# A change to a kernel

A Trainium2 kernel in Tile. Each change is traced through the code before it is run; then its result is given, and at the end why.

## The inputs

From the reference program:

~~~python
kernel_name = 'mk_conv_preact_d4_conv_nchw128_4a3cc7'
~~~

The reference program's inputs, by name, type and shape:

~~~text
x: float32 [8, 128, 64, 64]
L0_conv_conv_w: float32 [64, 64, 3, 3]
L0_conv_conv_b: float32 [64]
L0_conv_expand_w: float32 [64, 128]
L0_conv_concat_w: float32 [128, 64]
L0_conv_concat_b: float32 [64]
L0_conv_ln_g: float32 [64]
L0_conv_ln_b: float32 [64]
L0_conv_in_w: float32 [64, 256]
L0_conv_in_b: float32 [256]
L0_conv_conv1d_w: float32 [3, 128]
L0_conv_conv1d_b: float32 [128]
L0_conv_xproj_w: float32 [128, 36]
L0_conv_dt_w: float32 [4, 128]
L0_conv_dt_b: float32 [128]
L0_conv_A_log: float32 [128, 16]
L0_conv_D_ssm: float32 [128]
L0_conv_out_w: float32 [128, 64]
L0_conv_out_b: float32 [64]
L1_conv_w_down: float32 [128, 128, 9]
L1_conv_w_up: float32 [128, 128, 9]
L1_conv_w_right: float32 [128, 128, 9]
L1_conv_w_left: float32 [128, 128, 9]
L2_conv_w1: float32 [128, 128, 5, 1]
L2_conv_w3: float32 [128, 1, 3, 1]
L2_conv_w4: float32 [128, 3, 1, 8]
L3_conv_offset_w: float32 [27, 128, 3, 3]
L3_conv_offset_b: float32 [27]
L3_conv_dcn_w: float32 [128, 128, 3, 3]
L3_conv_dcn_b: float32 [128]
L3_conv_gamma: float32 [128]
L3_conv_beta: float32 [128]
~~~

## The kernel

This version passes the check below. Parts that the changes do not touch are left out, as marked.

~~~python
from contextlib import ExitStack
import numpy as np
import concourse.bass as bass
import concourse.tile as tile
from concourse import mybir
from concourse._compat import with_exitstack
from concourse.masks import make_identity
F32 = mybir.dt.float32
I32 = mybir.dt.int32
AF = mybir.ActivationFunctionType
ALU = mybir.AluOpType
PSUM = bass.MemoryType.PSUM
DRAM = bass.MemoryType.DRAM
P = 128
B, C, H, W = 8, 128, 64, 64
HW = H * W
NB2 = B // 2
GC, D, DI, N, R, KC = 64, 64, 128, 16, 4, 3
T = 512
TR = T // W
NCH = HW // T
KK = 9
SIDE = H + 3
SX = W + 4
NT = HW // P
@with_exitstack
def conv_preact_kernel(ctx: ExitStack, tc: tile.TileContext, a: dict, out: bass.AP):
# ... lines 28 to 30 left out
    const = ctx.enter_context(tc.tile_pool(name="const", bufs=1))
    dram = ctx.enter_context(tc.tile_pool(name="dram", bufs=1, space=DRAM))
    ident = const.tile([P, P], F32, name="ident")
    make_identity(nc, ident)
    gmat = const.tile([P, P], F32, name="gmat")
    nc.gpsimd.memset(gmat, 0.25)
    gview = gmat.rearrange("p (g q) -> p g q", q=4)
    nc.gpsimd.affine_select(
        out=gview, in_=gview, pattern=[[-4, 32], [0, 4]], compare_op=ALU.is_ge,
# ... lines 40 to 45 left out
    eps = const.tile([P, 1], F32, name="eps")
    nc.gpsimd.memset(eps, 1e-5)
    x1d = [dram.tile([C, HW], F32, name=f"x1d{b}") for b in range(B)]
    x2d = [dram.tile([C, HW], F32, name=f"x2d{b}") for b in range(B)]
    od = [dram.tile([C, HW], F32, name=f"od{b}") for b in range(B)]
    x3d = [dram.tile([C, HW], F32, name=f"x3d{b}") for b in range(B)]
    tables = [dram.tile([SIDE * SX, 2 * C], F32, name=f"table{b}") for b in range(B)]
    mid = [dram.tile([P // 2, T], F32, name=f"bcd{i}") for i in range(2)], [
        [[dram.tile([DI, T], F32, name=f"{n}d{i}{h}") for n in ("dt", "u")] for h in range(2)] for i in range(2)
    ]
    norm1 = const.tile([P, B, 2], F32, name="norm1")
    A, Z = range(NB2), range(NB2, B)
    norm2 = const.tile([P, B, 2], F32, name="norm2")
    st = const.tile([P, B * NCH, 6], F32, name="bn_st")
    xp = ctx.enter_context(tc.tile_pool(name="x", bufs=1))
    w1 = ctx.enter_context(tc.tile_pool(name="l1", bufs=2))
    X = xp.tile([P, HW, NB2], F32, name="X")
    layer0(tc, a, ident, gmat, x_in, x1d, mid, norm1, Layer1First(tc, a, w1, x1d, norm1, X))
    with tc.tile_pool(name="l2w", bufs=1) as wp, tc.tile_pool(name="l2", bufs=2) as w2, tc.tile_pool(
        name="l3", bufs=2
    ) as w3, tc.tile_pool(name="l12ps", bufs=1, space=PSUM) as p2, tc.tile_pool(
        name="l3ps", bufs=2, space=PSUM
    ) as p3, tc.tile_pool(name="l3pr", bufs=1, space=PSUM) as pr, tc.manual_schedule():
        bank = p2.tile([P, T], F32, name="ps_l1")
        ps_l1 = bank[:, 0 : W * NB2].rearrange("p (w b) -> p w b", b=NB2)
        add = lambda tiles, ahead, b: residual(
            tc, w1, tiles, ahead, bank, gmat, eps, x1d, x2d, X, [(i, b[i]) for i in range(NB2)], norm2
        )
        first = add(lambda: w3.tile([P, Layer3.G3 * 4 * C], F32, tag="got", name="x_got", bufs=6), 4, A)
        for _ in range(NCH):
            next(first)
        two = Layer2(tc, a, ident, gmat, eps, x2d, x3d, tables, norm2, wp, w2, p2)
        three = Layer3(tc, a, ident, tables, od, st, wp, w3, p3, pr, X.rearrange("p n b -> p (n b)"))
        N = two.TICKS
        plans = {}
        for b in range(B):
            for when, what in two.plan(b).items():
                plans.setdefault(b * N + when, []).extend(what)
        ahead = []
        def spread(thread, steps, first, last):
            ahead.append((thread, steps, first, last))
        spread(first, 3 * NCH, 0, 12)
        for i in range(NB2):
            spread(load_x(tc, w1, x1d, norm1, X, i, Z[i]), NCH + 1, 4 * i, 4 * i + 4)
        n_l1 = 4 * (H - 1)
        L1A, L1Z = 18, NB2 * N - 22
        early = N - L1A
        L1R = L1Z + 40
        spread(add(lambda: w1.tile([P, T], F32, name="x1", bufs=3), 1, Z), NB2 * NCH, L1Z, L1R)
        step = propagate(tc, a, w1, ps_l1, X)
        next(step)
        kept = {}
        spread(two.keep(three.KEEP, kept), three.KEEP * NCH, B * N + 8, B * N + 72)
        taken = {}
        for n in range(min(plans), (B + 1) * N):
            b, i = n // N - 1, n % N
            if n < N:
                l1 = n >= L1A
            else:
                l1 = [(min(m, L1Z) - N) * (n_l1 - early) // (L1Z - N) for m in (n, n + 1)]
                l1 = l1[1] - l1[0]
            if l1:
                next(step)
            if b >= 0:
                three.tick(b, i, two.done, 1, n >= L1R)
            if l1:
                next(step)
            for f in plans.pop(n, ()):
                f()
            for k, (thread, steps, first, last) in enumerate(ahead):
                while first <= n and taken.get(k, 0) < -(-steps * min(n + 1 - first, last - first) // (last - first)):
                    taken[k] = taken.get(k, 0) + 1
                    next(thread)
        while three.late:
            three.tick()
        finish(tc, a, eps, od, x3d, y_out, st, const, kept, three.kept, X.rearrange("p n b -> p (n b)"))
def layer0(tc, a, ident, gmat, x_in, x1d, mid, norm1, layer1):
    nc = tc.nc
    bcd, dtu = mid
    CH = 2 * T
    CR = CH // W
    NCK = HW // CH
    with ExitStack() as ctx:
        wp = ctx.enter_context(tc.tile_pool(name="l0w", bufs=1))
        w2 = ctx.enter_context(tc.tile_pool(name="l0", bufs=2))
        pu = ctx.enter_context(tc.tile_pool(name="l0u", bufs=1, space=PSUM))
        pb = ctx.enter_context(tc.tile_pool(name="l0b", bufs=2, space=PSUM))
        py = ctx.enter_context(tc.tile_pool(name="l0y", bufs=1, space=PSUM))
        pl = ctx.enter_context(tc.tile_pool(name="l01", bufs=1, space=PSUM))
        pg = ctx.enter_context(tc.tile_pool(name="l0g", bufs=2, space=PSUM))
        def load(name, shape, *parts):
            t = wp.tile(shape, F32, name=name)
            for sl, src in parts:
                nc.sync.dma_start(t[sl], src)
            return t
        ALL, LO, HI = slice(0, P), slice(0, 64), slice(64, P)
        both = lambda src: ((LO, src), (HI, src))
        expand_t = load("expand_t", [P, D], (ALL, a["expand_t"]))
        concat_w = load("concat_w", [P, D], (ALL, a["concat_w"]))
# ... lines 145 to 153 left out
        c1_rows = w2.tile([P, KC * DI], F32, tag="xz", name="c1_rows", bufs=1)
# ... lines 155 to 163 left out
        with tc.manual_schedule():
            nc.scalar.preload_act_table_set("exp_and_others")
            nc.vector.tensor_add(out_b, out_b, concat_b)
            eps = wp.tile([P, 1], F32, name="eps0")
            nc.gpsimd.memset(eps, 1e-5)
            def ps_g(name):
                return pg.tile([P, T], F32, tag="g", name=name)
            avg = wp.tile([P, P], F32, name="avg")
# ... lines 172 to 176 left out
            ec = wp.tile([D, D], F32, name="ec")
            nc.vector.tensor_copy(ec, ps[LO, 0:D])
            row = wp.tile([D, 1], F32, name="row")
            nc.vector.reduce_sum(row, ec, axis=mybir.AxisListType.X)
            nc.vector.tensor_scalar_mul(row, row, -1.0 / D)
            ecc = wp.tile([D, D], F32, name="ecc")
# ... lines 183 to 185 left out
            cbc = wp.tile([P, 1], F32, name="cbc")
# ... lines 187 to 194 left out
            w_k = wp.tile([P, KC, DI], F32, name="w_k")
# ... lines 196 to 198 left out
            b_xc = wp.tile([DI, KC], F32, name="b_xc")
            nc.vector.tensor_copy(b_xc[:, 0:1], c1_w[:, 2:3])
            for i in (1, 2):
                nc.vector.tensor_add(b_xc[:, i : i + 1], b_xc[:, i - 1 : i], c1_w[:, 2 - i : 3 - i])
            nc.vector.tensor_scalar(b_xc, b_xc, in_b[:, 0:1], c1_b, ALU.mult, ALU.add)
            ps = ps_g("ps_dt")
            nc.tensor.matmul(ps[:, 0:DI], lhsT=xdt_t, rhs=dt_w, start=True, stop=True)
            w_dt = wp.tile([DI, DI], F32, name="w_dt")
# ... lines 207 to 209 left out
            m_y = wp.tile([P, 4, 32], F32, name="m_y")
# ... lines 211 to 216 left out
            def norm_product(mv, gm, name):
                ps = ps_g("ps_gn")
                nc.tensor.matmul(ps[:, 0:1], lhsT=gmat, rhs=mv[:, 0:1], start=True, stop=True)
                nc.vector.tensor_copy(gm, ps[:, 0:1])
                dm = w2.tile([P, 3], F32, name=f"{name}_dm")
                nc.vector.tensor_sub(dm[:, 0:1], mv[:, 0:1], gm)
                nc.vector.scalar_tensor_tensor(
                    dm[:, 1:2], dm[:, 0:1], dm[:, 0:1], mv[:, 1:2], ALU.mult, ALU.add
                )
                ps = ps_g("ps_gv")
                nc.tensor.matmul(ps[:, 0:1], lhsT=gmat, rhs=dm[:, 1:2], start=True, stop=True)
                nc.vector.tensor_copy(dm[:, 2:3], ps[:, 0:1])
                return dm[:, 2:3]
            total = B * NCK
            norm0 = {}
            S = {}
            events = {}
            variances = []
            def logs(halves):
                for e, ln in halves:
                    nc.scalar.activation(ln, e, AF.Ln, bias=1.0)
                for v, _ in variances:
                    nc.scalar.activation(v, v, AF.Ln, bias=eps)
                nc.scalar.preload_act_table_set("exp_and_others")
                for v, rs in variances:
                    nc.scalar.activation(rs, v, AF.Exp, scale=-0.5)
                variances.clear()
            def at(when, what):
                events.setdefault(when, []).append(what)
            def plan_stats(b, t0):
                st = w2.tile([P, 8, 6], F32, name="st0")
                def part(i):
                    xs = w2.tile([P, T], F32, name="x_st", bufs=3)
                    nc.sync.dma_start(xs, x_in[b][:, i * T : (i + 1) * T])
                    at_next = lambda: nc.vector.bn_stats(st[:, i, :], xs)
                    return at_next
                def done():
                    mv = w2.tile([P, 2], F32, name="mv0")
                    nc.vector.bn_aggr(mv, st.rearrange("p a s -> p (a s)"))
                    gm = w2.tile([P, 1], F32, name="gm0")
                    rs = w2.tile([P, 1], F32, name="rs0")
                    variances.append((norm_product(mv, gm, "n0"), rs))
                    norm0[b] = gm, rs
                for i in range(8):
                    box = {}
                    at(t0 + 2 * i, lambda i=i, box=box: box.update(f=part(i)))
                    at(t0 + 2 * i + 3, lambda box=box: box["f"]())
                at(t0 + 20, done)
            def plan_chunk(c):
                b, g = c // NCK, c % NCK
                r0 = g * CR
                t0 = 16 * c
                s = S[c] = {}
                lo, hi = max(0, r0 - 1), min(H, r0 + CR + 1)
                first = lo - (r0 - 1)
                n_rows = hi - lo
                def load_x():
                    s["xr"] = w2.tile([P, CR + 2, W], F32, name="xr", bufs=1)
                    nc.sync.dma_start(
                        s["xr"][:, first : first + n_rows, :], x_in[b].rearrange("p (r w) -> p r w", w=W)[:, lo:hi, :]
                    )
                def normalize():
                    gm, rs = norm0[b]
                    s["xn"] = w2.tile([P, CR + 2, W], F32, name="xn", bufs=3)
                    sl = slice(first, first + n_rows)
                    nc.vector.tensor_scalar(s["xn"][:, sl, :], s["xr"][:, sl, :], gm, rs, ALU.subtract, ALU.mult)
                def half_x(h, rows=LO):
                    return s["xn"][rows, 1 + 8 * h : 9 + 8 * h, :].rearrange("p r w -> p (r w)")
                def t_product():
                    ps = ps_g("ps_t")
                    for h, sl in enumerate((LO, HI)):
                        nc.tensor.matmul(ps[sl, :], lhsT=ecc, rhs=half_x(h), start=True, stop=True)
                    s["tc"] = w2.tile([P, T], F32, name="tcen", bufs=1)
                    s["sq"] = w2.tile([P, T], F32, name="sq", bufs=1)
                    nc.scalar.activation(s["sq"], ps, AF.Square, bias=cbc)
                    nc.scalar.activation(s["tc"], ps, AF.Identity, bias=cbc)
                def t_var():
                    ps = ps_g("ps_var")
                    nc.tensor.matmul(ps, lhsT=avg, rhs=s["sq"], start=True, stop=True)
                    nc.scalar.copy(s["sq"], ps)
                    variances.append((s["sq"], s["sq"]))
                def t_norm():
                    q = s["q"] = w2.tile([P, KC - 1 + T], F32, name="q")
                    if g == 0:
                        nc.gpsimd.memset(q[LO, 0 : KC - 1], 0.0)
                    nc.gpsimd.tensor_mul(q[:, KC - 1 :], s["tc"], s["sq"])
                def t_edge():
                    q = s["q"]
                    if g:
                        nc.scalar.copy(q[LO, 0 : KC - 1], S[c - 1]["q"][HI, T:])
                    nc.scalar.copy(q[HI, 0 : KC - 1], q[LO, T:])
                def xs_product():
                    s["xz"] = w2.tile([DI, 6, T], F32, name="xz", bufs=1)
# ... lines 310 to 316 left out
                    for h, ps in enumerate(pss):
                        edge = KC - 1 if g == 0 and h == 0 else 0
                        x = s["xz"][:, h]
                        nc.scalar.activation(x[:, edge:], ps[:, edge:], AF.Identity, bias=b_xc[:, 2:3])
                        for i in range(edge):
                            nc.scalar.activation(
                                x[:, i : i + 1], ps[:, i : i + 1], AF.Identity, bias=b_xc[:, i : i + 1]
                            )
                def z_product():
                    pss = [ps_g("ps_z") for _ in range(2)]
                    for ps, sl in zip(pss, (LO, HI)):
                        nc.tensor.matmul(ps, lhsT=in_w[sl, DI:], rhs=s["q"][sl, KC - 1 :], start=True, stop=True)
                    for h, ps in enumerate(pss):
                        nc.scalar.activation(s["xz"][:, 2 + h], ps, AF.Identity, bias=in_b[:, 1:2])
                def silu():
                    act = w2.tile([DI, 4, T], F32, name="act")
                    nc.scalar.activation(act, s["xz"][:, 0:4], AF.Silu)
                    nc.scalar.preload_act_table_set("exp_and_others")
                    s["xc"], s["zs"] = act[:, 0:2], act[:, 2:4]
                def v_product(h):
                    if h == 0:
                        s["e"], s["rv"], s["w"] = (s["xz"][:, 2 * i : 2 * i + 2] for i in range(3))
                    ps = ps_g("ps_v")
                    nc.tensor.matmul(ps, lhsT=w_dt, rhs=s["xc"][:, h], start=True, stop=True)
                    nc.scalar.activation(s["e"][:, h], ps, AF.Abs, bias=dt_b)
                    nc.scalar.activation(s["rv"][:, h], ps, AF.Relu, bias=dt_b)
                def v_exp():
                    nc.scalar.activation(s["e"], s["e"], AF.Exp, scale=-1.0)
                def v_round():
                    nc.vector.tensor_scalar(s["w"], s["e"], 1.0, 1.0, ALU.add, ALU.subtract)
                def v_rest():
                    nc.gpsimd.tensor_sub(s["w"], s["e"], s["w"])
                def v_log():
                    logs([(s["e"], s["e"])])
                def v_sum(h):
                    w, dt = s["w"][:, h], s["rv"][:, h]
                    nc.gpsimd.tensor_add(w, w, s["e"][:, h])
                    nc.gpsimd.tensor_add(dt, w, dt)
                    nc.gpsimd.tensor_mul(w, dt, s["xc"][:, h])
                def v_store(h):
                    for k, t in enumerate((s["rv"], s["w"])):
                        nc.sync.dma_start(dtu[c % 2][h][k], t[:, h])
                def bc_product():
                    ps = ps_g("ps_bc")
                    for h in range(2):
                        nc.tensor.matmul(
                            ps[32 * h : 32 * h + 32], lhsT=xproj_w[:, R:], rhs=s["xc"][:, h], start=True, stop=True
                        )
                    bc = w2.tile([2 * 2 * N, T], F32, name="bc_n", bufs=1)
                    nc.scalar.copy(bc, ps[0 : 2 * 2 * N])
                    nc.sync.dma_start(bcd[c % 2], bc)
                def bc_spread(h):
                    b_in = s["b_in"] = w2.tile([P, T], F32, tag="tcen", name="b_in", bufs=1)
                    s["C", h] = w2.tile([P, T], F32, name="C")
                    for i, t in enumerate((b_in, s["C", h])):
                        at = 32 * h + N * i
                        nc.sync.dma_start(t, bcd[c % 2][at : at + N, :].unsqueeze(1).to_broadcast([N, 8, T]))
                def b_copy(h):
                    s["B", h] = pb.tile([P, T], F32, name="ps_b")
                    nc.scalar.copy(s["B", h], s["b_in"])
                def y_gate(h):
                    y = s["y", h] = w2.tile([DI, T], F32, name="y")
                    nc.vector.scalar_tensor_tensor(y, s["xc"][:, h], d_ssm, s["ps_y", h], ALU.mult, ALU.add)
                def y_mul(h):
                    y = s["y", h]
                    nc.gpsimd.tensor_mul(y, y, s["zs"][:, h])
                taps = [4] + [k for k in range(9) if k != 4]
                def conv_taps(ks):
                    if 4 in ks:
                        s["ps_c"] = ps_g("ps_c")
                        s["res"] = w2.tile([P, 2, T], F32, name="res", bufs=1)
# ... lines 388 to 399 left out
                    if taps[-1] in ks:
                        for h, sl in enumerate((HI, LO)):
                            nc.scalar.activation(
                                s["res"][HI, h], s["ps_c"][sl], AF.Relu, bias=conv_b[sl]
                            )
                def y_product():
                    ps = ps_g("ps_o")
                    for h, sl in enumerate((LO, HI)):
                        nc.tensor.matmul(ps[sl], lhsT=ec, rhs=half_x(h), start=True, stop=False)
                    for h, sl in enumerate((LO, HI)):
                        nc.tensor.matmul(ps[sl], lhsT=out_w, rhs=s["y", h], start=False, stop=True)
                    for h, sl in enumerate((LO, HI)):
                        nc.scalar.activation(s["res"][LO, h], ps[sl], AF.Relu, bias=out_b[sl])
                def out_load(h):
                    s["xo", h] = w2.tile([P, T], F32, tag="x_st", name="x_o", bufs=3)
                    at = g * CH + h * T
                    nc.sync.dma_start(s["xo", h], x_in[b][:, at : at + T])
                def out_add(h):
                    res = s["res"][:, h]
                    nc.gpsimd.tensor_add(res, res, s["xo", h])
                def out_store(h):
                    at = g * CH + h * T
                    nc.sync.dma_start(x1d[b][:, at : at + T], s["res"][:, h])
                def out_stats():
                    if g == 0:
                        s["st"] = w2.tile([P, 8, 6], F32, name="st1")
                    else:
                        s["st"] = S[c - 1]["st"]
                    for h in range(2):
                        nc.vector.bn_stats(s["st"][:, 2 * g + h, :], s["res"][:, h])
                def out_norm():
                    mv = w2.tile([P, 2], F32, name="mv1")
                    nc.vector.bn_aggr(mv, s["st"].rearrange("p a s -> p (a s)"))
                    variances.append((norm_product(mv, norm1[:, b, 0:1], "n1"), norm1[:, b, 1:2]))
                def also(f, *args):
                    return lambda: f(*args)
                at(t0 - 33, load_x)
                at(t0 - 27, normalize)
                at(t0 - 26, t_product)
# ... lines 439 to 458 left out
                at(t0 - 9, v_rest)
                at(t0 - 8, v_log)
                for i, ks in enumerate((taps[0:3], taps[3:5], taps[5:7], taps[7:9])):
                    at(t0 + 12 + i, also(conv_taps, ks))
                at(t0 + 20, y_product)
                for h in range(2):
                    at(t0 + 18 + h, also(out_load, h))
                    at(t0 + 21 + h, also(out_add, h))
                    at(t0 + 22 + h, also(out_store, h))
                at(t0 + 24, out_stats)
                if g == NCK - 1:
                    at(t0 + 28, out_norm)
            def where(i):
                return i // 16, i // 8 % 2, i // 2 % 4, 2 * (i % 2)
            steps = {}
            def spread(i, k, t):
                c, h, r, j0 = where(i)
                for j in (0, 1):
                    d = 32 * (j0 + j) + 8 * r
                    src = dtu[c % 2][h][k][d : d + 8, :]
                    nc.sync.dma_start(t[:, j], src.unsqueeze(0).to_broadcast([N, 8, T]))
            def step_dt(i):
                steps[i] = {"da": w2.tile([P, 2, T], F32, name="da", bufs=5)}
                spread(i, 0, steps[i]["da"])
            def step_u(i):
                steps[i]["hb"] = w2.tile([P, 2, T], F32, name="hb", bufs=6)
                spread(i, 1, steps[i]["hb"])
            def step_decay(i):
                _, _, r, j0 = where(i)
                da = steps[i]["da"]
                for j in (0, 1):
                    nc.scalar.activation(da[:, j], da[:, j], AF.Exp, scale=a_neg[:, r, j0 + j : j0 + j + 1])
            def step_scan(i):
                c, h, r, j0 = where(i)
                s, st = S[c], steps[i]
                if r == 0 and j0 == 0:
                    s["carry", h] = w2.tile([P, 4, 4], F32, name="carry")
                hb = st["hb"]
                ub = pu.tile([P, 2, T], F32, name="ps_ub")
                nc.vector.tensor_mul(ub, hb, s["B", h].unsqueeze(1).to_broadcast([P, 2, T]))
                for j in (0, 1):
                    if h:
                        start = s["carry", 0][:, r, j0 + j : j0 + j + 1]
                    elif c % NCK:
                        start = S[c - 1]["carry", 1][:, r, j0 + j : j0 + j + 1]
                    else:
                        start = 0.0
                    nc.vector.tensor_tensor_scan(
                        hb[:, j, :], st["da"][:, j, :], ub[:, j, :], start, ALU.mult, ALU.add
                    )
            def step_carry(i):
                c, h, r, j0 = where(i)
                nc.gpsimd.tensor_copy(S[c]["carry", h][:, r, j0 : j0 + 2], steps[i]["hb"][:, :, T - 1])
            def step_weigh(i):
                c, h, r, j0 = where(i)
                hb = steps[i]["hb"]
                nc.gpsimd.tensor_mul(hb, hb, S[c]["C", h].unsqueeze(1).to_broadcast([P, 2, T]))
            def round_sum(i):
                c, h, r, _ = where(i)
                if r == 0:
                    S[c]["ps_y", h] = py.tile([DI, T], F32, name="ps_y")
                for j in range(4):
                    nc.tensor.matmul(
                        S[c]["ps_y", h][32 * j : 32 * j + 32, :],
                        lhsT=m_y[:, r, :],
                        rhs=steps[i + j // 2]["hb"][:, j % 2, :],
                        start=(r == 0), stop=(r == 3),
                    )
            n_steps = 16 * total
            layer1.begin(16 * NCK, n_steps // 2 + 38, pl.tile([P, T], F32, name="ps_l1"))
            for c in range(total):
                plan_chunk(c)
                if c % NCK == 0:
                    plan_stats(c // NCK, 16 * c - 64)
            for i in range(min(events), n_steps + 60):
                if 0 <= i < n_steps:
                    step_scan(i)
                layer1.add(i)
                if 0 <= i + 4 < n_steps:
                    step_dt(i + 4)
                if i % 2 and 0 <= i - 3 < n_steps:
                    round_sum(i - 3)
                if 0 <= i + 3 < n_steps:
                    step_u(i + 3)
                if 0 <= i + 2 < n_steps:
                    step_decay(i + 2)
                if 0 <= i - 1 < n_steps:
                    step_carry(i - 1)
                    step_weigh(i - 1)
                for what in events.pop(i, ()):
                    what()
                layer1.products(i)
            layer1.rest()
            logs([])
def run(thread):
    for _ in thread:
        pass
class Layer1First:
    def __init__(self, tc, a, wp, x1d, norm1, X):
        self.tc, self.a, self.wp, self.x1d, self.norm1, self.X = tc, a, wp, x1d, norm1, X
    def begin(self, batch, first, bank):
        ps = bank[:, 0 : W * NB2].rearrange("p (w b) -> p w b", b=NB2)
        self.steps = propagate(self.tc, self.a, self.wp, ps, self.X)
        self.batch, self.first = batch, first
        self.loads, self.open = {}, False
        for i in range(NB2):
            self.loads[batch * (i + 1) + 26] = load_x(self.tc, self.wp, self.x1d, self.norm1, self.X, i, i)
        next(self.steps)
    def add(self, i):
        if self.open:
            next(self.steps)
            self.open = False
    def products(self, i):
        for first, thread in self.loads.items():
            if i >= first:
                next(thread, None)
        if i >= self.first:
            self.open = next(self.steps, None) is not None
    def rest(self):
        run(self.steps)
def load_x(tc, pool, x1d, norm1, X, i, b):
    nc = tc.nc
    gm, rs = norm1[:, b, 0:1], norm1[:, b, 1:2]
    shift = pool.tile([P, 1], F32, name="shift")
    nc.vector.scalar_tensor_tensor(shift, gm, -1.0, rs, ALU.mult, ALU.mult)
    x = None
    for s in range(0, HW + T, T):
        last, x = x, None
        if s < HW:
            x = pool.tile([P, T], F32, name="x1", bufs=3)
            nc.sync.dma_start(x, x1d[b][:, s : s + T])
        if last is not None:
            nc.scalar.activation(X[:, s - T : s, i], last, AF.Identity, bias=shift, scale=rs)
        yield 1
def propagate(tc, a, wp, ps, X):
    nc = tc.nc
    K, PAD = 9, 4
    for name in ("w_down", "w_up", "w_right", "w_left"):
        w = wp.tile([P, K, P], F32, tag="w_dir", name=name, bufs=1)
        nc.sync.dma_start(w, a[name])
        if name == "w_down":
            yield 0
        order = "p (h w) b -> p h w b" if name in ("w_down", "w_up") else "p (h w) b -> p w h b"
        v = X.rearrange(order, w=W)
        reverse = name in ("w_up", "w_left")
        for s in range(1, H):
            cur = H - 1 - s if reverse else s
            prev = cur + 1 if reverse else cur - 1
            for k in [PAD] + [k for k in range(K) if k != PAD]:
                c0, c1 = max(0, PAD - k), min(W, W + PAD - k)
                nc.tensor.matmul(
                    ps[:, c0:c1, :],
                    lhsT=w[:, k, :],
                    rhs=v[:, prev, c0 + k - PAD : c1 + k - PAD, :],
                    start=(k == PAD),
                    stop=(k == K - 1),
                )
            yield 1
            nc.vector.scalar_tensor_tensor(v[:, cur], ps, 0.0, v[:, cur], ALU.max, ALU.add)
            yield 2
def group_norm(tc, pool, ps, gmat, eps, st):
    nc = tc.nc
    mv = pool.tile([P, 2], F32, name="gn_mv")
    nc.vector.bn_aggr(mv, st.rearrange("p a s -> p (a s)"))
    yield
    nc.tensor.matmul(ps[:, 0:1], lhsT=gmat, rhs=mv[:, 0:1], start=True, stop=True)
    yield
    n = pool.tile([P, 4], F32, name="gn", bufs=4)
    gm, rs, shift, dm = (n[:, i : i + 1] for i in range(4))
    nc.vector.tensor_copy(gm, ps[:, 0:1])
    nc.vector.tensor_sub(dm, mv[:, 0:1], gm)
    nc.vector.scalar_tensor_tensor(rs, dm, dm, mv[:, 1:2], ALU.mult, ALU.add)
    yield
    nc.tensor.matmul(ps[:, 1:2], lhsT=gmat, rhs=rs, start=True, stop=True)
    yield
    nc.scalar.activation(rs, ps[:, 1:2], AF.Sqrt, bias=eps)
    yield
    nc.vector.reciprocal(rs, rs)
    nc.vector.scalar_tensor_tensor(shift, gm, -1.0, rs, ALU.mult, ALU.mult)
    yield rs, shift
def residual(tc, pool, tiles, ahead, ps, gmat, eps, x1d, x2d, X, parts, norm2):
    nc = tc.nc
    todo = [(i, b, g) for i, b in parts for g in range(NCH)]
    x = {}
    for n in range(-ahead, len(todo)):
        if n + ahead < len(todo):
            i, b, g = todo[n + ahead]
            x[n + ahead] = tiles()[:, 0:T]
            nc.sync.dma_start(x[n + ahead], x1d[b][:, g * T : (g + 1) * T])
        if n < 0:
            continue
        i, b, g = todo[n]
        s = slice(g * T, (g + 1) * T)
        if g == 0:
            st = pool.tile([P, NCH, 6], F32, name="st2")
        nc.vector.tensor_add(x[n], x[n], X[:, s, i])
        nc.sync.dma_start(x2d[b][:, s], x[n])
        nc.vector.bn_stats(st[:, g, :], x[n])
        if g == NCH - 1:
            *_, norm = group_norm(tc, pool, ps, gmat, eps, st)
            for k in range(2):
                nc.vector.tensor_copy(norm2[:, b, k : k + 1], norm[k])
        yield
class Layer2:
    TICKS = 96
    def __init__(self, tc, a, ident, gmat, eps, x2d, x3d, tables, norm2, wp, w2, pp):
        self.tc, self.ident, self.gmat, self.eps = tc, ident, gmat, eps
        self.x2d, self.x3d, self.tables, self.norm2 = x2d, x3d, tables, norm2
        self.w2, self.pp, self.wp = w2, pp, wp
        nc = self.nc = tc.nc
        self.w1 = wp.tile([P, 5, P], F32, name="w1")
        nc.sync.dma_start(self.w1, a["w1"])
        self.w3 = wp.tile([P, 3], F32, name="w3")
        nc.sync.dma_start(self.w3, a["w3"])
        self.w4s = wp.tile([P, 3, 8], F32, name="w4s")
        nc.sync.dma_start(self.w4s, a["w4"])
        self.offw = wp.tile([P, KK, 32], F32, name="offw")
        nc.vector.memset(self.offw, 0.0)
        nc.sync.dma_start(self.offw[:, :, 0 : 3 * KK], a["offset_w"])
        self.offb = wp.tile([P, 1], F32, name="offb")
# ... lines 679 to 682 left out
        self.w4 = wp.tile([P, 3, P], F32, name="w4")
# ... lines 684 to 688 left out
        base_i = w2.tile([P, NT, 3, 3, 2], I32, tag="fi", name="base_i", bufs=1)
# ... lines 690 to 699 left out
        self.base = wp.tile([P, NT, 2 * KK], F32, name="base")
        nc.vector.tensor_copy(self.base, base_i.rearrange("p t i j c -> p t (i j c)"))
    def plan(self, b):
        nc, w2, pp = self.nc, self.w2, self.pp
        events = {}
        def at(when, f, *args):
            events.setdefault(when, []).append(lambda: f(*args))
        rows = lambda ap: ap.rearrange("p (r w) -> p r w", w=W)
        x2_rows, x3_rows = rows(self.x2d[b]), rows(self.x3d[b])
        S = {}
        def clear():
            zero = w2.tile([SIDE, 4 * C], F32, tag="x3h", name="zero", bufs=1)
            nc.vector.memset(zero, 0.0)
            tab = self.tables[b].rearrange("(y x) c -> y x c", x=SX)
            for x0 in (0, 2 + W):
                nc.sync.dma_start(tab[:, x0 : x0 + 2, :], zero.rearrange("p (x c) -> p x c", x=2))
            for y, c0, c1 in ((0, 0, 2 * C), (1, 0, C), (2 + H, 0, 2 * C)):
                nc.sync.dma_start(tab[y, 2 : 2 + W, c0:c1], zero[0:W, c0:c1])
        def x2_load(g):
            lo, hi = max(0, g * TR - 1), min(H, g * TR + TR + 3)
            S["x2", g] = w2.tile([P, TR + 4, W], F32, name="x2")
            at_ = lo - (g * TR - 1)
            nc.sync.dma_start(S["x2", g][:, at_ : at_ + hi - lo, :], x2_rows[:, lo:hi, :])
            S["in", g] = lo, hi, at_
        def x2_norm(g):
            rs, shift = (self.norm2[:, b, i : i + 1] for i in range(2))
            lo, hi, at_ = S["in", g]
            S["xn", g] = w2.tile([P, TR + 4, W], F32, name="xn2")
            sl = slice(at_, at_ + hi - lo)
            nc.scalar.activation(S["xn", g][:, sl, :], S["x2", g][:, sl, :], AF.Identity, bias=shift, scale=rs)
        def t1_rows(g, top):
            return (0, 1) if top else (g * TR + 1, min(H, g * TR + TR + 1))
        def t1_product(g, top=False):
            a0, a1 = t1_rows(g, top)
            ps = S["ps_t1"] = pp.tile([P, TR, W], F32, tag="l2a", name="ps_t1")
            for k in (2, 0, 1, 3, 4):
# ... lines 736 to 739 left out
                nc.tensor.matmul(
                    ps[:, o0 - a0 : o1 - a0, :],
                    lhsT=self.w1[:, k, :],
                    rhs=S["xn", g][:, i0 + o0 : i0 + o1, :],
                    start=(k == 2),
                    stop=(k == 4),
                )
        def t1_copy(g, top=False):
            a0, a1 = t1_rows(g, top)
            if ("t1", g) not in S:
                t1 = S["t1", g] = w2.tile([P, TR + 2, W], F32, name="t1")
                if g == 0:
                    nc.vector.memset(t1[:, 0, :], 0.0)
                else:
                    nc.scalar.copy(t1[:, 0:2, :], S["t1", g - 1][:, TR : TR + 2, :])
                if g == NCH - 1:
                    nc.vector.memset(t1[:, TR + 1, :], 0.0)
            r = 1 - g * TR
            nc.scalar.copy(S["t1", g][:, a0 + r : a1 + r, :], S["ps_t1"][:, 0 : a1 - a0, :])
        def t4_product(g):
            ps = S["t4", g] = pp.tile([P, TR, W], F32, tag="l2b", name="ps_t4")
            for k in (1, 0, 2):
                dx = 2 * (k - 1)
                c0, c1 = max(0, -dx), min(W, W - dx)
                nc.tensor.matmul(
                    ps[:, :, c0:c1],
                    lhsT=self.w4[:, k, :],
                    rhs=S["xn", g][:, 1 : 1 + TR, c0 + dx : c1 + dx],
                    start=(k == 1),
                    stop=(k == 2),
                )
        def t3_start(g):
            acc = S["acc", g] = pp.tile([P, TR, W], F32, tag="l2a", name="ps_t3")
            nc.scalar.activation(acc, S["t1", g][:, 0:TR, :], AF.Identity, scale=self.w3[:, 0:1])
        def t3_gate(g):
            acc, t1, t4 = S["acc", g], S["t1", g], S["t4", g]
            nc.vector.scalar_tensor_tensor(acc, t1[:, 1 : 1 + TR, :], self.w3[:, 1:2], acc, ALU.mult, ALU.add)
            t3 = w2.tile([P, TR, W], F32, name="t3")
            nc.vector.scalar_tensor_tensor(t3, t1[:, 2 : 2 + TR, :], self.w3[:, 2:3], acc, ALU.mult, ALU.add)
            nc.vector.tensor_mul(t4, t3, t4)
            nc.vector.tensor_add(t3, S["x2", g][:, 1 : 1 + TR, :], t4)
            S["x3", g] = t3.rearrange("p r w -> p (r w)")
            nc.sync.dma_start(self.x3d[b][:, g * T : (g + 1) * T], S["x3", g])
        def x3_stats(g):
            if g == 0:
                S["st"] = w2.tile([P, NCH, 6], F32, name="st3")
            nc.vector.bn_stats(S["st"][:, g, :], S["x3", g])
        def x3_norm_stats(n):
            if n == 0:
                ps = pp.tile([P, T], F32, tag="l2a", name="gn_ps")
                S["norm"] = group_norm(self.tc, w2, ps, self.gmat, self.eps, S["st"])
            S["n3"] = next(S["norm"])
        HR = H // 2
        def x3_load(u):
            r0 = u * HR
            lo, hi = max(0, r0 - 1), min(H, r0 + HR + 1)
            S["x3h"] = w2.tile([P, HR + 2, W], F32, name="x3h", bufs=1)
            S["at"] = slice(lo - (r0 - 1), hi - (r0 - 1))
            if u:
                nc.vector.memset(S["x3h"][:, HR + 1, :], 0.0)
            nc.sync.dma_start(S["x3h"][:, S["at"], :], x3_rows[:, lo:hi, :])
        def x3_norm():
            rs, shift = S["n3"]
            v = S["x3h"][:, S["at"], :]
            nc.scalar.activation(v, v, AF.Identity, bias=shift, scale=rs)
        def tokens(t0):
            bank = "l2b" if t0 % 4 else "l2a"
            ps = S["tok", t0] = pp.tile([P, 2, 2, P], F32, tag=bank, name="ps_tok")
            for j in range(2):
                for dy in range(2):
                    r = 1 + 2 * ((t0 + j) % (NT // 2)) + dy
                    nc.tensor.transpose(
                        ps[:, j, dy, :], S["x3h"][:, r : r + 2, :].rearrange("p r w -> p (r w)"), self.ident
                    )
        def tokens_out(t0):
            if t0 % 4 == 0:
                S["tok"] = w2.tile([P, 4, 2, C], F32, name="tok")
            tok, j0 = S["tok"], t0 % 4
            nc.scalar.copy(tok[:, j0 : j0 + 2], S.pop(("tok", t0)))
            if j0 == 0:
                return
            tab = self.tables[b].rearrange("(y x) c -> x y c", x=SX)
            t0 -= j0
# ... lines 823 to 830 left out
        def offsets(ks, u):
            if 4 in ks:
                S["off"] = pp.tile([P, TR, W], F32, tag="l2b", name="ps_off")
# ... lines 834 to 847 left out
        def offsets_copy():
            omc = S["omc"] = w2.tile([P, T], F32, tag="t3", name="omc")
            nc.scalar.activation(omc, S["off"].rearrange("p r w -> p (r w)"), AF.Identity, bias=self.offb)
        def offsets_turn():
            ps = S["ps_om"] = pp.tile([P, 4, 4, 32], F32, tag="l2a", name="ps_om")
            for m in range(4):
                nc.tensor.transpose(
                    ps[:, m].rearrange("p j o -> p (j o)"), S["omc"][:, m * P : (m + 1) * P], self.ident
                )
        def offsets_out(u):
            ps = S["ps_om"]
            if u == 0:
                S["om"] = w2.tile([P, NT, 3 * KK], F32, name="om", bufs=1)
            om = S["om"][:, u * 16 : u * 16 + 16, :].rearrange("p (j m) o -> p m j o", m=4)
            for m in range(4):
                nc.scalar.copy(om[:, m], ps[:, m, :, 0 : 3 * KK])
        def yx(ap):
            v = ap.rearrange("p t (k c) -> p t k c", c=2)
            return v[:, :, :, 0], v[:, :, :, 1]
        def tile18(name, tag=None):
            return w2.tile([P, NT, 2 * KK], F32, tag=tag or name, name=name, bufs=1)
        def positions():
            pos = S["pos"] = tile18("pos")
            nc.vector.tensor_add(pos, S["om"][:, :, 0 : 2 * KK], self.base)
            nc.vector.tensor_scalar(pos, pos, -2.0, float(H), ALU.max, ALU.min)
            S["mask"] = w2.tile([P, NT, KK], F32, name="mask", bufs=1)
            nc.scalar.activation(S["mask"], S["om"][:, :, 2 * KK :], AF.Sigmoid)
        def floors():
            fi = w2.tile([P, NT, 2 * KK], I32, name="fi", bufs=1)
            nc.vector.tensor_copy(fi, S["pos"])
            fl = S["fl"] = tile18("fl")
            nc.vector.tensor_copy(fl, fi)
            up = S["up"] = tile18("up", "fi")
            nc.vector.tensor_tensor(up, fl, S["pos"], ALU.is_gt)
            nc.vector.tensor_sub(fl, fl, up)
        def fractions():
            nc.vector.tensor_sub(S["pos"], S["pos"], S["fl"])
            nc.vector.tensor_scalar(S["up"], S["pos"], -1.0, 1.0, ALU.mult, ALU.add)
            S["wgt"] = w2.tile([P, NT, KK, 4], F32, name="wgt")
            S["idx"] = w2.tile([P, NT, KK], I32, name="idx")
            fy, fx = yx(S["fl"])
            lin = S["lin"] = w2.tile([P, NT, KK], F32, name="lin", bufs=1)
            nc.vector.scalar_tensor_tensor(lin, fy, float(SX), fx, ALU.mult, ALU.add)
            nc.vector.tensor_scalar_add(S["idx"], lin, float(2 * SX + 2))
        def weights(dy):
            lo, hi = S["up"], S["pos"]
            nc.vector.tensor_mul(S["lin"], S["mask"], yx((lo, hi)[dy])[0])
            for dx, w in enumerate((lo, hi)):
                nc.vector.tensor_mul(S["wgt"][:, :, :, 2 * dx + dy], S["lin"], yx(w)[1])
            if dy:
                self.done[b] = S["idx"], S["wgt"]
        for g in range(NCH):
            t = 4 * g
            at(t - 4, x2_load, g)
# ... lines 902 to 932 left out
        at(82, weights, 1)
        return events
    def keep(self, batches, kept):
        room = [(tag, n) for tag, n in (("x2", 1), ("xn2", 1), ("t1", 1), ("t3", 1), ("tok", 2)) for _ in range(2)]
        todo = [(b, g) for b in range(B - batches, B) for g in range(NCH)]
        for tag, n in room + [("x3h", 4)]:
            t = self.w2.tile([P, n * T], F32, tag=tag, name="x3k", bufs=1 if tag == "x3h" else 2)
            for i in range(n):
                b, g = todo.pop(0)
                kept[b, g] = t[:, i * T : (i + 1) * T]
                self.nc.sync.dma_start(kept[b, g], self.x3d[b][:, g * T : (g + 1) * T])
                yield
class Layer3:
    PAIR, G3, WT = 2, 3, 4
    KEEP = 2
    def __init__(self, tc, a, ident, tables, od, st, wp, w2, pp, pr_pool, more):
        nc = self.nc = tc.nc
        self.ident, self.tables, self.od, self.st = ident, tables, od, st
        self.w2, self.pp, self.more = w2, pp, more
        self.dcn_w = wp.tile([P, KK, P], F32, name="dcn_w")
        nc.sync.dma_start(self.dcn_w, a["dcn_w"])
        self.dcn_b = wp.tile([P, 1], F32, name="dcn_b")
        nc.sync.dma_start(self.dcn_b, a["dcn_b"])
        self.prod = pr_pool.tile([P, 2, T], F32, name="prod")
        self.samp, self.blocks, self.kept = {}, {}, {}
        self.late = {}
        self.n = 0
    def later(self, ticks, f, *args):
        self.late.setdefault(self.n + ticks, []).append(lambda: f(*args))
    def block_weights(self, done, n):
        b, t = n // (NT // self.WT), n % (NT // self.WT) * self.WT
        if n in self.blocks or b not in done:
            return
        w = self.prod[:, n % 2, self.G3 * C : self.G3 * C + self.WT * KK * 2]
        w = self.blocks[n] = w.rearrange("p (t k q) -> p t k q", k=KK, q=2)
        self.nc.scalar.copy(w, done[b][1][:, t : t + self.WT, :, 0:2])
    def gather(self, b, t, k0, done, halves, more):
        nc, G3 = self.nc, self.G3
# ... lines 971 to 976 left out
        if not more:
            got = self.w2.tile([P, G3, 4, C], F32, name="got", bufs=6)
# ... lines 979 to 999 left out
        if t % self.PAIR == self.PAIR - 1:
            self.later(4, self.convolve, b, t + 1 - self.PAIR, k0)
    def sides(self, halves, got, prod):
        nc = self.nc
        if halves == 2:
            nc.vector.tensor_add(got[:, :, 0:2, :], prod, got[:, :, 2:4, :])
        else:
            nc.vector.tensor_add(prod[:, :, 0, :], prod[:, :, 0, :], got[:, :, 2, :])
            nc.vector.tensor_add(got[:, :, 1, :], prod[:, :, 1, :], got[:, :, 3, :])
            nc.vector.tensor_add(got[:, :, 0, :], prod[:, :, 0, :], got[:, :, 1, :])
    def turn(self, halves, got, t, k0):
        nc = self.nc
        ps = self.pp.tile([P, self.G3, P], F32, name="ps_s")
        for k in range(self.G3):
            if halves == 1:
                nc.tensor.transpose(ps[:, k, :], got[:, k, 0, :], self.ident)
                continue
            for q in range(2):
                nc.tensor.matmul(ps[:, k, :], lhsT=got[:, k, q, :], rhs=self.ident, start=(q == 0), stop=(q == 1))
        self.later(1, self.keep, ps, t, k0)
    def keep(self, ps, t, k0):
        if t % self.PAIR == 0:
            self.samp[k0] = self.w2.tile([P, self.G3, self.PAIR * P], F32, name="samp", bufs=4)
        col = t % self.PAIR * P
        self.nc.scalar.copy(self.samp[k0][:, :, col : col + P], ps)
    def convolve(self, b, t0, k0):
        nc, N2, samp = self.nc, self.PAIR * P, self.samp[k0]
        if k0 == 0:
            self.ps_o = self.pp.tile([P, N2], F32, name="ps_o", bufs=1)
        ps = self.ps_o
        for k in range(k0, k0 + self.G3):
            nc.tensor.matmul(
                ps, lhsT=self.dcn_w[:, k, :], rhs=samp[:, k - k0, :], start=(k == 0), stop=(k == KK - 1)
            )
        if k0 + self.G3 == KK:
            self.later(1, self.biased, b, t0, ps)
    def biased(self, b, t0, ps):
        nc, N2 = self.nc, self.PAIR * P
        n = (b - B + self.KEEP) * NCH + t0 // 4
        if t0 % 4 == 0 and n < 0:
            self.out = self.w2.tile([P, T], F32, name="o_out")
        elif t0 % 4 == 0:
            if n % 3 == 0:
                self.place = self.w2.tile([P, self.G3 * 4 * C], F32, tag="got", name="o_kept", bufs=6)
            self.out = self.kept[b, t0 // 4] = self.place[:, n % 3 * T : (n % 3 + 1) * T]
        o = self.out[:, t0 % 4 * P : t0 % 4 * P + N2]
        nc.scalar.activation(o, ps, AF.Identity, bias=self.dcn_b)
        if t0 % 4:
            self.later(2, self.store, b, t0 // 4, self.out)
    def store(self, b, g, out):
        if (b, g) not in self.kept:
            self.nc.sync.dma_start(self.od[b][:, g * T : (g + 1) * T], out)
        self.nc.vector.bn_stats(self.st[:, b * NCH + g, :], out)
    def tick(self, b=None, i=0, done=None, halves=2, more=False):
        for f in self.late.pop(self.n, ()):
            f()
        if b is not None:
            self.gather(b, i // 3, i % 3 * self.G3, done, halves, more)
        self.n += 1
def finish(tc, a, eps, od, x3d, y_out, st, wp, x3k, odk, room):
    nc = tc.nc
    E, AHEAD = 2 * T, 8
    gamma = wp.tile([P, 1], F32, name="gamma")
    nc.sync.dma_start(gamma, a["gamma"])
    beta = wp.tile([P, 1], F32, name="beta")
    nc.sync.dma_start(beta, a["beta"])
    todo = [(b, g) for b in range(B) if (b, 0) not in odk for g in range(HW // E)]
    def place(n):
        at = n % AHEAD * 2 * E
        return room[:, at : at + E], room[:, at + E : at + 2 * E]
    def loads(n):
        if n < len(todo):
            b, g = todo[n]
            for t, d in zip(place(n), (x3d, od)):
                nc.sync.dma_start(t, d[b][:, g * E : (g + 1) * E])
    for n in range(AHEAD):
        loads(n)
    mv = wp.tile([P, 2], F32, name="bn_mv")
    nc.vector.bn_aggr(mv, st.rearrange("p a s -> p (a s)"))
    sc = wp.tile([P, 1], F32, name="bn_sc")
# ... lines 1080 to 1082 left out
    shift = wp.tile([P, 1], F32, name="bn_shift")
# ... lines 1084 to 1086 left out
    parts = []
# ... lines 1088 to 1143 left out
def kernel(**inputs):
# ... lines 1145 to 1148 left out
    for name, v in layouts({k: np.asarray(v) for k, v in inputs.items()}).items():
        v = np.ascontiguousarray(v)
        arrays[f"in_{name}"] = v
        args[name] = nc.dram_tensor(f"in_{name}", v.shape, mybir.dt.from_np(v.dtype), kind="ExternalInput").ap()
    out = nc.dram_tensor("out", (B, C, H, W), F32, kind="ExternalOutput").ap()
# ... lines 1154 to 1157 left out
~~~

## The check

Each version is built for the chip and then run in the instruction-level simulator with its race detector on. The run must end, and the outputs must be finite and agree with the reference within bounds. A version can fail by a data race, a semaphore race, a deadlock, NaN or inf, wrong values, a read of memory that it has not written, or a refusal by the build. The simulator fills memory that was never written with NaN and refuses most reads of bytes that still belong to an earlier tile. Tile gives a tile its slot at its first write; tiles of one tag take their slots in the order in which the code first writes them, while other ready work may be reordered; a deadlock over slots is found when the kernel is built.

## Change 1, to the kernel above

~~~diff
--- before.py
+++ after.py
@@ -68,10 +68,12 @@
     ) as p3, tc.tile_pool(name="l3pr", bufs=1, space=PSUM) as pr, tc.manual_schedule():
         bank = p2.tile([P, T], F32, name="ps_l1")
         ps_l1 = bank[:, 0 : W * NB2].rearrange("p (w b) -> p w b", b=NB2)
+        def parts(b):
+            return [(0, b[0], g) for g in range(NCH)] + [(i, b[i], g) for g in range(NCH) for i in range(1, NB2)]
         add = lambda tiles, ahead, b: residual(
-            tc, w1, tiles, ahead, bank, gmat, eps, x1d, x2d, X, [(i, b[i]) for i in range(NB2)], norm2
+            tc, w1, tiles, ahead, bank[:, 2 * P :], gmat, eps, x1d, x2d, X, b, norm2
         )
-        first = add(lambda: w3.tile([P, Layer3.G3 * 4 * C], F32, tag="got", name="x_got", bufs=6), 4, A)
+        first = add(lambda: w3.tile([P, Layer3.G3 * 4 * C], F32, tag="got", name="x_got", bufs=6), 4, parts(A))
         for _ in range(NCH):
             next(first)
         two = Layer2(tc, a, ident, gmat, eps, x2d, x3d, tables, norm2, wp, w2, p2)
@@ -84,14 +86,14 @@
         ahead = []
         def spread(thread, steps, first, last):
             ahead.append((thread, steps, first, last))
-        spread(first, 3 * NCH, 0, 12)
+        spread(first, 3 * NCH, 0, NCH)
         for i in range(NB2):
-            spread(load_x(tc, w1, x1d, norm1, X, i, Z[i]), NCH + 1, 4 * i, 4 * i + 4)
+            spread(load_x(tc, w1, x1d, norm1, X, i, Z[i]), NCH + 1, 1, NCH + 2)
         n_l1 = 4 * (H - 1)
-        L1A, L1Z = 18, NB2 * N - 22
-        early = N - L1A
+        L1A, L1Z = 4, NB2 * N - 22
+        early = N - L1A + NCH
         L1R = L1Z + 40
-        spread(add(lambda: w1.tile([P, T], F32, name="x1", bufs=3), 1, Z), NB2 * NCH, L1Z, L1R)
+        spread(add(lambda: w1.tile([P, T], F32, name="x1", bufs=3), 1, [(i, Z[i], g) for i in range(NB2) for g in range(NCH)]), NB2 * NCH, L1Z, L1R)
         step = propagate(tc, a, w1, ps_l1, X)
         next(step)
         kept = {}
@@ -100,7 +102,7 @@
         for n in range(min(plans), (B + 1) * N):
             b, i = n // N - 1, n % N
             if n < N:
-                l1 = n >= L1A
+                l1 = (n >= L1A) + (L1A <= n < L1A + NCH)
             else:
                 l1 = [(min(m, L1Z) - N) * (n_l1 - early) // (L1Z - N) for m in (n, n + 1)]
                 l1 = l1[1] - l1[0]
@@ -110,8 +112,12 @@
                 three.tick(b, i, two.done, 1, n >= L1R)
             if l1:
                 next(step)
+            if l1 > 1:
+                next(step)
             for f in plans.pop(n, ()):
                 f()
+            if l1 > 1:
+                next(step)
             for k, (thread, steps, first, last) in enumerate(ahead):
                 while first <= n and taken.get(k, 0) < -(-steps * min(n + 1 - first, last - first) // (last - first)):
                     taken[k] = taken.get(k, 0) + 1
@@ -465,9 +471,9 @@
                     at(t0 + 18 + h, also(out_load, h))
                     at(t0 + 21 + h, also(out_add, h))
                     at(t0 + 22 + h, also(out_store, h))
-                at(t0 + 24, out_stats)
+                at(t0 + 23, out_stats)
                 if g == NCK - 1:
-                    at(t0 + 28, out_norm)
+                    at(t0 + 24, out_norm)
             def where(i):
                 return i // 16, i // 8 % 2, i // 2 % 4, 2 * (i % 2)
             steps = {}
@@ -525,7 +531,7 @@
                         start=(r == 0), stop=(r == 3),
                     )
             n_steps = 16 * total
-            layer1.begin(16 * NCK, n_steps // 2 + 38, pl.tile([P, T], F32, name="ps_l1"))
+            layer1.begin(16 * NCK, n_steps // 2 + 13, pl.tile([P, T], F32, name="ps_l1"))
             for c in range(total):
                 plan_chunk(c)
                 if c % NCK == 0:
@@ -562,7 +568,7 @@
         self.batch, self.first = batch, first
         self.loads, self.open = {}, False
         for i in range(NB2):
-            self.loads[batch * (i + 1) + 26] = load_x(self.tc, self.wp, self.x1d, self.norm1, self.X, i, i)
+            self.loads[batch * (i + 1) + 10] = load_x(self.tc, self.wp, self.x1d, self.norm1, self.X, i, i)
         next(self.steps)
     def add(self, i):
         if self.open:
@@ -638,8 +644,8 @@
     yield rs, shift
 def residual(tc, pool, tiles, ahead, ps, gmat, eps, x1d, x2d, X, parts, norm2):
     nc = tc.nc
-    todo = [(i, b, g) for i, b in parts for g in range(NCH)]
-    x = {}
+    todo = parts
+    x, sts = {}, {}
     for n in range(-ahead, len(todo)):
         if n + ahead < len(todo):
             i, b, g = todo[n + ahead]
@@ -650,7 +656,8 @@
         i, b, g = todo[n]
         s = slice(g * T, (g + 1) * T)
         if g == 0:
-            st = pool.tile([P, NCH, 6], F32, name="st2")
+            sts[b] = pool.tile([P, NCH, 6], F32, name="st2", bufs=4)
+        st = sts[b]
         nc.vector.tensor_add(x[n], x[n], X[:, s, i])
         nc.sync.dma_start(x2d[b][:, s], x[n])
         nc.vector.bn_stats(st[:, g, :], x[n])
~~~

### Trace

1. Hunks in order.
- `parts(b)`: the first residual takes batch 0's eight chunks, then chunk-major over i = 1..3. `group_norm` gets `bank[:, 256:]`.
- `first` is spread over ticks 0..8. The four `load_x` threads for Z are spread over 1..10 (X, tags `shift`, `x1`).
- `L1A` = 4, `early` = 100, and the Z residual gets an explicit list.
- `l1` becomes 2 for n = 4..11, with two extra `next(step)`.
- `out_stats` moves to t0+23 and `out_norm` to t0+24.
- `layer1.begin` first becomes 269. The layer-0 `load_x` threads start at 64(i+1)+10.
- `residual` keeps `sts[b]`, and `st2` gets bufs=4.

2. Is the start of `load_x` consistent with the passing constant? NCK = 4096/1024 = 4 and batch = 64. Batch b's last chunk is c = 4b+3, so t0 = 64b+48.
- Passing code: `out_norm` ran at 64b+76 and the load started at 64(b+1)+26 = 64b+90.
- New code: `out_norm` runs at 64b+72 and the load starts at 64b+74.
- The gap falls from 14 ticks to 2.

3. Who writes `norm1[:, b, 1:2]`? `out_norm` writes `norm1[:, b, 0:1]` at once through `norm_product`. The reciprocal deviation is only queued: `variances.append((norm_product(...), norm1[:, b, 1:2]))`. The write is `nc.scalar.activation(rs, v, AF.Exp, scale=-0.5)` inside `logs`.
- The printed callers are `v_log`, placed by `at(t0 - 8, v_log)`, and the final `logs([])`.
- `v_log` therefore fires at ticks 16c−8: 56, 72, 88, and so on.
- In the passing code `out_norm` at 76 was served by `v_log` at 88, and the load began at 90, which agrees with the constant 26.

4. In the new code both events fall on tick 72 for b = 0, so does `v_log` come after `out_norm`? `at` appends in planning order, and `plan_chunk(c)` runs for rising c.
- `out_norm` belongs to c = 3 (48+24 = 72). `v_log` belongs to c = 5 (80−8 = 72).
- The list at tick 72 holds `out_norm` first and `v_log` later, so rs is traced at 72.
- `layer1.products(74)` then reads both columns in `scalar_tensor_tensor(shift, gm, -1.0, rs, ...)`, after both writes.
- For b = 3 the tick is 264, with c = 15 before c = 17, and the load starts at 266.
- For b = 6 the tick is 456 with c = 29.
- For b = 7 the tick is 520, no chunk 33 exists, and `logs([])` serves it.

5. Tick 72 may also see `plan_stats`' `done`: t0 = 16c−64, plus 20, gives 64b−44, which is 84 for b = 2. That does not coincide with tick 72. The `n1_dm` tile has one allocation per batch.

6. `out_stats` at t0+23 reads `res[:, 0]` and `res[:, 1]`. The `out_add` calls run at t0+21 and t0+22, so both halves are final. `out_store(1)` at t0+23 only reads the same tile. x1d[b] is fully traced as stored at 64b+71, before the first load at 64b+74. Schedule lines 439–458 are left out, so the neighbouring uses of tag `g` at t0+24 cannot be listed. `norm_product` writes and copies out each `ps_g` tile within one call.

7. Does layer-0 propagation at tick 269 outrun the load of X for i = 3? The thread starts at 266. Call m (tick 266+m) loads chunk m and writes chunk m−1 to X, so chunk g is written at 267+g.
- `products(269)` first advances the load, which writes chunk 2, and then issues the matmuls for s = 1 reading row 0.
- Row s is read as `prev` at 269+s and updated by `add` at 269+s. It lies in chunk s//8, written at 267+s//8.
- Row 63 needs chunk 7, written at 274, and is touched at 332.
- 252 steps end at tick 520, inside the loop bound of 572. After exhaustion `next(self.steps, None)` returns None and `open` stays False.

8. Does a Z load overwrite X before the first residual has read it? Batch 0's chunks are consumed by the eight `next(first)` calls before the loop. With 24 steps over ticks 0..8, taken reaches 3(n+1), so tick n handles chunk n for i = 1, 2, 3.
- `load_x` has 9 steps over 1..10, and taken = n at tick n. Call n writes chunk n−2.
- Chunk g of X is read at tick g and overwritten at tick g+2. The last chunk is read at 7 and overwritten at 9.
- The total of `next(first)` calls is 8+24 = 32, the number of yields.

9. Does the second propagation read rows before they are loaded? It runs two steps per tick for n = 4..11, ahead of the `ahead` loop of that tick.
- Tick 4 does s = 1, 2 and needs chunk 0, written at tick 2.
- Tick 7 reaches row 8, in chunk 1, written at tick 3.
- Tick 11 reaches row 16, in chunk 2, written at tick 4.
- All chunks are in by tick 9. The `next(step)` calls remain paired, matmuls then add.

10. Step count: ticks 4..95 give 92 steps plus 8 extra, which is 100 = `early`. The remaining 152 steps are spread over 362−96 = 266 ticks, at most one per tick. The sum is 252 at n = 361, and the Z residual starts at 362. The generator yields 1+504 times, and exactly that many calls are made.

11. Can four interleaved `load_x` threads deadlock on slots?
- `x1` has 3 slots and each thread holds one tile across a tick. At tick 1, threads 0..3 each run `pool.tile(name="x1", bufs=3)` and a `dma_start`, with `last` None, so tiles a, b, c, d are written.
- Tile d needs a slot, so tile a, b or c must be released. Tile a is released by its activation in thread 0's second call at tick 2.
- That activation needs the DMA of a and `shift`, and not the DMA of e, so data alone does not close a cycle on `x1`.
- `shift` is `pool.tile([P, 1], name="shift")` in `w1` with bufs=2. All four are written at tick 1, and each lives until its thread's last activation at tick 9.
- Shifts 2 and 3 need shifts 0 and 1 released, which requires all eight activations of thread 0 or thread 1.

12. Following the cycle. Tiles of a tag are first written in code order: a0, b0, c0, d0, a1, b1, c1, d1, and so on.
- a0, b0 and c0 take the three slots. The activations on a0 and b0 free two slots, which under free reordering go to d0 and a1.
- c0 and d0 stay held, because their activations read shift 2 and shift 3, which have no slot.
- Under free reordering one slot cycles: a1 frees it, b1 takes and frees it, and then c1 takes it and is also stuck on shift 2.
- The slots would now hold c0, d0 and c1. d1 and a2 could never be written, so thread 0 would never finish and shift 0 would never be released.
- The cycle holds under free reordering, and a fixed order only tightens it.
- In the passing code the threads ran at 4i..4i+3, one after another, so at most two shifts were live.

13. Remaining places.
- `bank[:, 256:258]` is disjoint from `ps_l1` columns 0..255 but lies in the same bank. The three `group_norm` runs at tick 7 come after a complete matmul group and its add, so their `start=True` clears no open group. Tile serializes same-bank engine pairs.
- `st2` has three tiles live at once against 4 slots, a growth of 384 bytes per partition.
- `gn` has bufs=4 and each tile is copied to `norm2` at once.
- `x_got` has 5 tiles live against 6 slots.

14. Weighing. The data orderings in steps 4–10 close. The deadlock over `shift` (2 slots, 4 live) is certain, and a deadlock over slots is found when the kernel is built, before any simulated fault could appear. The forecast is a deadlock.

Verdict before the run: it deadlocks (chance of passing: 4 in 100).

### Result

The version deadlocked.

~~~text
DeadlockException: Deadlock detected!
Tile shift_15870 (needed by I-15871, InstTensorScalarPtr from kernel.py::589) is waiting for a slot of tag 'shift' (without tag= or offset=, a tile's tag is its name) of pool 'l1' (bufs=2); all of that tag's slots are held by shift_15862, shift_15866.
If the tiles on a line above must be live at the same time, raise bufs= for their tag or give some of them another tag.
  line 1161, in kernel: with tile.TileContext(nc) as tc:
~~~

## Trying a fix

Steps 11 and 12 found this fault: `shift_15870`, the third live `shift`, waits while `shift_15862` and `shift_15866` hold both slots of pool `l1` (bufs=2). The four interleaved `load_x` threads need four slots, so `load_x` must declare `bufs=4`.

~~~diff
--- before.py
+++ after.py
@@ -586,5 +586,5 @@
     nc = tc.nc
     gm, rs = norm1[:, b, 0:1], norm1[:, b, 1:2]
-    shift = pool.tile([P, 1], F32, name="shift")
+    shift = pool.tile([P, 1], F32, name="shift", bufs=4)
     nc.vector.scalar_tensor_tensor(shift, gm, -1.0, rs, ALU.mult, ALU.mult)
     x = None
~~~

Four slots hold all four shifts, so every activation can run once its `x1` load lands. `x1` still has three slots: the fourth thread's first load waits for thread 0's activation at tick 2, which needs no later load, so the chain advances if that activation may pass the waiting load. A scheduler bound to full program order would deadlock there instead. The two added columns cost little space, though left-out tiles keep the total unknown. Chance of passing: 77 in 100.

The patched version passed the check.

The pass confirms that four `shift` slots suffice beside three `x1` slots, so the order over `x1` that the forecast feared did not arise. The patch cures the fault for the check, adds no wait and gives up no overlap or part of the change, only two small slots. The printed lines show no other place to mend. The patched version was not run on a chip.

## Why change 1 failed

The deciding rule is in the message: without `tag=`, a tile's tag is its name, and a tag without its own `bufs=` takes the pool's two slots. The allocation in `load_x` is the same in the passing kernel. There `4 * i, 4 * i + 4` finished each thread's nine calls before the next thread began, so four `shift` tiles never had to be live together.

On a chip. The build stops while the instructions are being ordered, so no program exists and nothing reaches a chip.

The trace in hindsight. Steps 11 and 12 decided it by counting four live `shift` tiles against two slots. The message confirms that wait but does not name `x1`, so step 12's path through it is not shown. The pass bears out step 11's remark that `x1` alone closes no cycle: its three slots are unchanged in the patched version.

Step 7 says "252 steps end at tick 520". The last matmuls fall at 520 and the last add at 521, still below 572.

Step 6 flagged left-out schedule lines and did not rest on them.

The patched version keeps the timings of steps 2–10, `bank[:, 2 * P :]` and `st2`, and it passes with them together in the simulator. None was tested alone.

To carry over. When a change makes generator threads that ran one after another run side by side, count for every tag they allocate how many tiles are live at once and compare that with the tag's `bufs`. Include small per-thread constants such as `shift`, which take the pool's default and live until the thread's last read. Fewer slots than tiles wanted is a fault only where the release of a held tile depends on a tile that waits; `x1` has three slots for four threads and the patched version passes, because its tiles can be released in turn.
